# A change to a kernel

A Trainium2 kernel in raw Bass. Each change is traced through the code before it is run; then its result is given, and at the end why.

## The inputs

From the reference program:

~~~python
kernel_name = 'mk_adj_resnorm_d2_adj_512_050c91'
_drawn_inputs = setup_inputs
def setup_inputs(seed: int = 0):
    np.random.seed(seed)
    _w = jnp.asarray
    def _rec_inputs():
        import jax
        import jax.numpy as jnp
        _gk = jax.random.key(seed)
        x = -0.0002928 + 1 * jax.random.normal(jax.random.fold_in(_gk, 1), (3327, 512), jnp.float32)
        _a = jax.random.bernoulli(jax.random.fold_in(_gk, 2), 0.00961827, (3327, 3327))
        _af = _a.astype(jnp.float32)
        adj = _af
        return x, adj
    x, adj = _rec_inputs()
    def _L0_gnn_setup():
        import jax, jax.numpy as jnp
        import numpy as np
        N = 8192
        D = 512
        L = 2
        NEG_SLOPE = 0.01
        def _gat_layer(x, W, adj):
            proj = x @ W
            Wh, Ws = jnp.split(proj, 2, axis=-1)
            scores = Wh @ Ws.T
            a = jax.nn.softmax(scores, axis=-1) * adj
            out = a @ Wh
            out = out + x
            return jax.nn.leaky_relu(out, NEG_SLOPE)
        key = jax.random.key(seed)
        k1, k2, k3 = jax.random.split(key, 3)
        inputs = jax.random.normal(k1, (N, D), dtype=jnp.float32)
        adj = jax.random.randint(k2, (N, N), 0, 2).astype(jnp.float32)
        W_stack = jax.random.normal(k3, (L, D, 2 * D), dtype=jnp.float32) * (1.0 / np.sqrt(D))
        return {'inputs': inputs, 'adj': adj, 'W_stack': W_stack}
    _L0_gnn_all = _L0_gnn_setup()
    _L0_gnn_in = {k: v for k, v in _L0_gnn_all.items() if k in ('W_stack', )}
    del _L0_gnn_all
    def _L1_gnn_setup():
        import jax, jax.numpy as jnp
        import numpy as np
        def _bin_sign(v):
            return jnp.sign(v)
        def _bin_sign_z(v):
            return jnp.maximum(jnp.sign(v), 0.0)
        key = jax.random.key(seed)
        k1, k2, k3 = jax.random.split(key, 3)
        N, D_IN, D_OUT = (8192, 512, 512)
        x = jax.random.normal(k1, (N, D_IN), dtype=jnp.float32)
        support = jax.random.uniform(k2, (N, N), dtype=jnp.float32)
        weight = jax.random.normal(k3, (D_OUT, D_IN), dtype=jnp.float32)
        return {'x': x, 'support': support, 'weight': weight}
    _L1_gnn_all = _L1_gnn_setup()
    _L1_gnn_in = {k: v for k, v in _L1_gnn_all.items() if k in ('weight', )}
    del _L1_gnn_all
    return {
        "x": x,
        "adj": adj,
        "L0_gnn_W_stack": _L0_gnn_in["W_stack"],
        "L1_gnn_weight": _L1_gnn_in["weight"],
    }
def setup_inputs(seed=0):
    import zlib
    import numpy as np
    out = dict(_drawn_inputs(seed))
    spreads = {}
    factors = {}
    for name, (base, spread) in spreads.items():
        noise = np.random.default_rng([zlib.crc32(name.encode()), seed]).standard_normal(out[name].shape)
        drawn = base * np.exp(spread * noise) if base else spread * noise
        out[name] = jnp.asarray(drawn.astype(out[name].dtype))
    for name, factor in factors.items():
        out[name] = (out[name] * factor).astype(out[name].dtype)
    return out
~~~

## The kernel

This version passes the check below. Parts that the changes do not touch are left out, as marked.

~~~python
import math
from contextlib import ExitStack
import concourse.bass as bass
from concourse import mybir
from concourse.alu_op_type import AluOpType as ALU
ACT = mybir.ActivationFunctionType
F32 = mybir.dt.float32
F32R = mybir.dt.float32r
F16 = mybir.dt.float16
BF16 = mybir.dt.bfloat16
U16 = mybir.dt.uint16
U32 = mybir.dt.uint32
AX_X = mybir.AxisListType.X
REDUCE_MAX = bass.bass_isa.ReduceOp.max
P = 128
HI, LO = 0, 1
BANK = 512
# ... lines 18 to 64 left out
def build(nc, N, x, adj, adj_t, w_stack, weight, out):
    NP, D = x.shape
    T = NP // P
    DC = D // P
    J = T // 2
    LAYERS = w_stack.shape[0]
    assert T == 4 * WIDE + 2 and D == BANK
    with ExitStack() as whole:
        def sem(name):
            return whole.enter_context(nc.semaphore(name))
        def keep(name, shape, dt):
            return whole.enter_context(nc.sbuf_tensor(name, shape, dt))
        kept = {
# ... lines 78 to 80 left out
            "evict": keep("evict", [P, T], F32),
            "var_eps": keep("var_eps", [P, T], F32),
# ... lines 83 to 89 stand in the diff
            "exp_done", "masked", "probs_hi", "probs_split", "mixed", "accumulated", "x_used", "rows_done",
            "adj_checked", "pad_zeroed", "weight_loaded", "negative_made", "signs_made", "signs_turned",
            "above", "bits_turned", "sign_products", "products_kept")}
        sems.update({name: [sem(f"{name}{r}") for r in range(count)] for name, count in (
# ... lines 94 to 96 left out
        sems["q_ready"] = [[sem(f"q_ready{b}{n}") for n in range(3)] for b in (0, 1)]
        sems["probs_ready"] = [[sem(f"probs_ready{b}{u}") for u in (0, 1)] for b in range(LAG)]
        dram = {
            "out": out, "x_first": x, "adj": adj, "adj_t": adj_t, "w_stack": w_stack, "weight": weight,
            "x_mid": nc.dram_tensor("x_mid", [NP, D], F32, kind="Internal").ap(),
# ... lines 102 to 107 stand in the diff
            values_at = ceil_div(nc.sbuf_base, 32) * 32
            held = {
                "values": s.enter_context(nc.sbuf_tensor("values", [P, T, 2, D], F16)),
                "keys_t": s.enter_context(nc.sbuf_tensor("keys_t", [P, 2, 7, 2, 2 * WIDE * P], F16)),
                "keys_last": s.enter_context(nc.sbuf_tensor("keys_last", [P, 2, DC, 2 * P], F16)),
                "banks": s.enter_context(nc.psum_tensor("banks", [P, 8, BANK], F32)),
            }
            def small(name, shape, dt):
                return s.enter_context(nc.sbuf_tensor(name, shape, dt))
            def at(offset, name, shape, dt):
                return nc.alloc_sbuf_tensor_at(name, shape, dt, offset=ARENA + offset)
            projects = [project(nc, sems, layer, dram, kept, held, small, at, T, DC, D) for layer in range(LAYERS)]
            held["products_r"] = nc.alloc_sbuf_tensor_at("products_r", [P, T, D], F32R, offset=values_at)
            signs = {}
            binary = binary_layer(nc, sem, sems, LAYERS, dram, kept, held, small, at, signs, T, DC, D)
# ... lines 123 to 156 left out
SCALE, KEY_SCALE_INV2, NEG_INV2, OUT_SCALE, W_SCALE = 0, 1, 2, 3, 4
B12, B11, B21, B22, T1, T2, T3, T4 = range(8)
A11, A12, A21, A22, S1, S2, S3, S4 = range(8)
STEPS = 7
# ... lines 161 to 167 stand in the diff
    if layer == layers - 1 and pair == pairs - 1:
        return ()
    return (0, 2, 4, 5, 6) if layer == 0 and pair >= pairs - 4 else (0, 2, 4, 6)
def casts_of(layer, layers, pairs):
    return sum(len(cast_steps(layer, pair, layers, pairs)) for pair in range(pairs))
ARENA = 150496
AT_W16, AT_X16, AT_X_T, AT_Q_EVEN, AT_KB, AT_VB, AT_SUM_ROWS, AT_KEY_ROWS, AT_X_ROWS = (
# ... lines 175 to 180 stand in the diff
def project(nc, sems, layer, dram, kept, held, small, at, T, DC, D):
    norms2, row_scale, evict = (kept[n] for n in ("norms2", "row_scale", "evict"))
    scales = kept["scales"][:, layer]
    values, keys_t, keys_last, p_rows = (held[n] for n in ("values", "keys_t", "keys_last", "banks"))
# ... lines 185 to 188 left out
        sems[n] for n in ("w_loaded", "w_seen", "w_peak", "w_peak_all", "w_scale_ready", "w_hi", "w_split", "squared",
                          "norm_peak", "norm_all", "row_scale_ready", "evict_ready"))
    x_loaded, x_turned = sems["x_loaded"], sems["x_turned"]
    x_hi, x_lo, rows_made, rows_copied, keys_summed, queries_begun, queries_summed = (
        sems[n] for n in ("x_hi", "x_lo", "rows_made", "rows_copied", "keys_summed", "queries_begun",
                          "queries_summed"))
    keys_hi, keys_lo, values_hi, values_lo, sums_hi, sums_lo = (
        sems[n] for n in ("keys_hi", "keys_lo", "values_hi", "values_lo", "sums_hi", "sums_lo"))
    keys_turned, sums_stored = sems["keys_turned"], sems["sums_stored"]
    mixed, accumulated, scores_read, stored, adj_checked, masked = (
        sems[n] for n in ("mixed", "accumulated", "scores_read", "stored", "adj_checked", "masked"))
    W2 = w_stack.shape[2]
    H = D // 2
# ... lines 202 to 208 stand in the diff
    last_pair = J - 1
    w16 = at(AT_W16, f"w16_p{layer}", [P, 2, DC, W2], F16)
    x16 = at(AT_X16, f"x16_p{layer}", [P, X_RING, 2, D], F16)
    x_t = at(AT_X_T, f"x_t_p{layer}", [P, RING, 2 * DC, P], F16)
# ... lines 213 to 222 left out
    facts = small(f"facts_p{layer}", [P, 24], F32)
    roots = small(f"roots_p{layer}", [P, 2, T], F32)
# ... lines 225 to 227 left out
    if layer == 0:
# ... lines 229 to 234 stand in the diff
        g = first_tile + t
        return 16 * (g // RING + 1)
    def turn_sem(t):
        return x_turned[(first_tile + t) % RING]
# ... lines 239 to 246 left out
    def piece_of(k):
        return k // 2, slice(k % 2 * D, (k % 2 + 1) * D)
    def load_piece(sp, n):
        c, cols = piece_of(n % PIECES)
# ... lines 251 to 257 stand in the diff
        dve.reduce_max(facts[:, 12 + k:13 + k], w_piece[:], AX_X, apply_absolute_value=True).then_inc(w_seen, 1)
    def peak_of_pieces(dve):
        pieces = DC if layer == 0 else PIECES
        dve.wait_ge(w_seen, pieces if layer == 0 else DC + pieces)
        dve.reduce_max(facts[:, 0:1], facts[:, 12:12 + pieces], AX_X).then_inc(w_peak, 1)
# ... lines 263 to 268 stand in the diff
        chain.link(dve.tensor_scalar(facts[:, 2:3], facts[:, 1:2], LEAST_BOUND, None, ALU.max))
        chain.link(dve.reciprocal(facts[:, 3:4], facts[:, 2:3]))
        chain.link(dve.tensor_scalar(facts[:, 4:5], facts[:, 3:4], TOP, None, ALU.mult))
        dve.tensor_tensor(scales[:, W_SCALE:W_SCALE + 1].bitcast(U32), facts[:, 4:5].bitcast(U32),
                          exponent[:, 0:1], ALU.bitwise_and).then_inc(w_scale_ready, 1)
        dve.wait_ge(w_scale_ready, layer + 1)
    def piece_hi(act, k):
        c, cols = piece_of(k)
        act.wait_ge(piece_sem(PIECES + k), landed_piece(PIECES + k))
        act.wait_ge(w_scale_ready, layer + 1)
        act.activation(w16[:, HI, c, cols], w_piece[:], ACT.Copy,
# ... lines 280 to 286 stand in the diff
        bits = spare.bitcast(U32)
# ... lines 288 to 291 left out
    def scale_rows(dve, tiles):
        top_over_root(dve, row_scale[:, tiles], norms2[:, tiles], roots[:, 0, tiles]).then_inc(row_scale_ready, 1)
# ... lines 294 to 327 left out
    def turned(t):
# ... lines 329 to 334 stand in the diff
    def load_x(sp, i):
        if first_pair + i >= RING:
            sp.wait_ge(load_sem(i), landed_load(i) - 16)
        if layer > 0:
            last = (first_pair - 1) * STEPS + min(i // 2, WIDE)
            sp.wait_ge(mixed, 2 * last + 2)
            for u in (0, 1):
                sp.wait_ge(stored[u], 16 * (first_pair - J + i + 1))
        sp.dma_start(x_rows[:, 2 * i:2 * i + 2], pairs_in[i]).then_inc(load_sem(i), 16)
    def turn_x(sp, t):
        sp.wait_ge(x_lo, first_tile + t + 1)
        if t >= RING:
            sp.wait_ge(rows_made, 2 * (first_tile + t - RING + 1))
        sp.dma_start_transpose(turned(t),
                               x16[:, t % X_RING].rearrange("p h d -> p (h d)")).then_inc(turn_sem(t), 16)
# ... lines 350 to 382 left out
    def x_lo_half(dve, t):
        dve.wait_ge(row_scale_ready, row_scales(t))
        dve.wait_ge(x_hi, first_tile + t + 1)
        dve.scalar_tensor_tensor(out=x16[:, t % X_RING, LO], in0=x_rows[:, t],
                                 scalar=row_scale[:, t:t + 1], in1=x16[:, t % X_RING, HI],
                                 op0=ALU.mult, op1=ALU.subtract).then_inc(x_lo, 1)
# ... lines 389 to 443 left out
    def copy_rows(act, t, side):
# ... lines 445 to 453 left out
        else:
# ... lines 455 to 458 left out
            elif i == 0 and layer > 0:
                for u in (0, 1):
# ... lines 461 to 489 stand in the diff
            if i >= 3:
                turn_keys(sp, i - 3)
            if 2 * i >= RING:
# ... lines 493 to 508 left out
    def pool_program(pool):
# ... lines 510 to 523 left out
        pool.wait_ge(norm_peak, layer + 1)
        pool.partition_all_reduce(facts[:, 6:7], facts[:, 5:6], P, REDUCE_MAX).then_inc(norm_all, 1)
        for i in range(last_pair):
            sum_keys(i)
            end_query_sums(pool, i)
# ... lines 529 to 536 stand in the diff
            act.wait_ge(load_sem(t // 2), landed_load(t // 2))
            if n >= 8:
                act.wait_ge(squared, n - 7)
            act.activation(squares[:, n % 8], x_rows[:, t], ACT.Square,
                           accum_out=norms2[:, t:t + 1]).then_inc(squared, 1)
        if layer == 0:
            square_rows(0)
            square_rows(1)
# ... lines 545 to 552 stand in the diff
            for t in range(FIRST + 2, T, 2):
# ... lines 554 to 564 left out
    def dve_program(dve):
        chain.engine = dve
        def square_rows(t):
# ... lines 568 to 577 stand in the diff
            dve.reduce_max(facts[:, 12 + c:13 + c], w_raw[:, c], AX_X,
                           apply_absolute_value=True).then_inc(w_seen, 1)
        if layer == 0:
            dve.wait_ge(squared, 2)
            scale_rows(dve, slice(0, 2))
# ... lines 583 to 595 stand in the diff
            x_lo_half(dve, 2)
            square_rows(FIRST + 1)
            x_lo_half(dve, 3)
            for t in range(FIRST + 3, T, 2):
                square_rows(t)
            dve.wait_ge(squared, 2 + (T - FIRST) // 2)
# ... lines 602 to 611 left out
    def pe_program(pe):
        def make_rows(t, side):
            i, two = t // 2, t % 2
            if i >= 2:
                pe.wait_ge(rows_copied, 4 * (first_pair + i - 1))
# ... lines 617 to 626 stand in the diff
            last.then_inc(rows_made, 1)
        if layer > 0:
            pe.wait_ge(scores_read, first_pair * (4 * WIDE + 2))
# ... lines 630 to 633 left out
    return {"pool": pool_program, "act": act_program, "dve": dve_program, "pe": pe_program, "sp": sp_program,
            "sp_tail": sp_tail, "turn_last_keys": turn_last_keys, "store_last_sums": store_last_sums,
            "sum_last_queries": sum_last_queries, "last_rows": last_rows, "copy_rows": copy_rows,
            "keys_hi_half": keys_hi_half, "values_hi_half": values_hi_half, "sums_hi_half": sums_hi_half,
# ... lines 638 to 644 stand in the diff
def attend(nc, sems, layer, layers, dram, kept, held, small, at, now, ahead, binary, signs, N, T, DC, D):
    norms2, var_eps, adj_low = (kept[n] for n in ("norms2", "var_eps", "adj_low"))
    scales = kept["scales"][:, layer]
    values, keys_t, keys_last, banks = (held[n] for n in ("values", "keys_t", "keys_last", "banks"))
    adj, adj_t, adj_t16, s_rows, x_first = (dram[n] for n in ("adj", "adj_t", "adj_t16", "s_rows", "x_first"))
    last_layer = ahead is None
# ... lines 651 to 654 left out
     probs_split, mixed, accumulated, x_used, rows_done, adj_checked, pad_zeroed) = (
        sems[n] for n in ("products_made", "scores_copied", "scores_read", "shift_ready", "drop_ready", "drop_done",
                          "exp_done", "masked", "probs_hi", "probs_split", "mixed", "accumulated", "x_used",
                          "rows_done", "adj_checked", "pad_zeroed"))
    q_ready, adj_loaded, probs_ready = sems["q_ready"], sems["adj_loaded"], sems["probs_ready"]
    row_loaded, first_loaded, stored = (sems[n] for n in ("row_loaded", "first_loaded", "stored"))
    rows_made, rows_copied, queries_summed, keys_lo, values_lo, sums_lo, keys_turned, sums_stored = (
        sems[n] for n in ("rows_made", "rows_copied", "queries_summed", "keys_lo", "values_lo", "sums_lo",
                          "keys_turned", "sums_stored"))
    own, adj_cast = sems["attend_chain"][layer], sems["adj_cast"]
    products_stored = sems["products_stored"]
# ... lines 666 to 668 left out
        above, bits_turned, sign_products, products_kept = (
            sems[n] for n in ("above", "bits_turned", "sign_products", "products_kept"))
    J = T // 2
# ... lines 672 to 675 left out
    windows = J * STEPS
    passes = ((HI, HI), (HI, LO), (LO, HI))
    pieces = ahead["pieces"] if ahead else 0
    piece_windows = {}
# ... lines 680 to 701 left out
    def late_tiles(w, *after):
        for u, steps in enumerate(after):
            i = (w - steps) // STEPS - 1
            if 0 <= i < J and (w - steps) % STEPS == 0:
                yield 2 * i + u, u
# ... lines 707 to 783 left out
    def sp_program(sp):
# ... lines 785 to 806 left out
        def load_x(i):
            if i == 0:
                sp.wait_ge(values_lo, first_pair + J)
                sp.wait_ge(queries_summed, 2 * (first_pair + J))
            for u in (0, 1):
                if last_layer and i >= 1:
                    sp.wait_ge(x_used, used(i, 0))
                elif first_pair + i >= 1:
                    sp.wait_ge(stored[u], 16 * (first_pair + i))
                t = 2 * i + u
                sp.dma_start(x_rows[:, u], x_in[t * P:(t + 1) * P, :]).then_inc(row_loaded[u], 16)
# ... lines 818 to 836 left out
        for w in range(windows + STEPS + 2):
            i, step = pair_of(w), step_of(w)
            if 0 <= w - 1 < windows:
                turn_probs(w - 1, 0)
                if w < windows:
                    load_adj(w, 1)
# ... lines 843 to 848 stand in the diff
                now["turn_last_keys"](sp)
                if last_layer:
                    sp.wait_ge(rows_made, 2 * T * layers)
# ... lines 852 to 893 left out
    def sign_product(pe, t):
        if t == 0:
            pe.wait_ge(signs_turned, 16 * DC)
        elif t < binary["made_here"]:
            pe.wait_ge(products_kept, t)
        elif t < T - 2:
            pe.wait_ge(scores_read, reads_before(windows - 3 + t % 2) + 4)
        else:
            pe.wait_ge(products_kept, t - 1)
        pe.wait_ge(bits_turned, 16 * (t + 1))
        for c in range(DC):
            last = pe.matmul(sign_bank(t), bits_t[:, c, :], signs_t[:, c], start=(c == 0), stop=(c == DC - 1))
        last.then_inc(sign_products, 1)
    if last_layer:
        signs["sign_product"] = sign_product
    def pe_program(pe):
        def strassen(w, name, q_block, k_block, first):
            cols = slice(step_of(w) * 2 * P, (step_of(w) + 1) * 2 * P)
            for c in range(2):
                for n, (qh, kh) in enumerate(passes):
                    last = pe.matmul(bank(w, name), queries(pair_of(w), q_block, qh, c),
# ... lines 915 to 917 left out
            last.then_inc(products_made, 1)
        def plain(w, name, u):
            for c in range(DC):
                for n, (qh, kh) in enumerate(passes):
                    last = pe.matmul(bank(w, name), queries(pair_of(w), (A11, A12, A21, A22)[2 * u + c // 2], qh, c % 2),
                                     keys_last[:, kh, c, :],
# ... lines 924 to 931 stand in the diff
            if piece == 0:
                if w >= 1:
                    pe.wait_ge(accumulated, through(w - 1, u))
# ... lines 935 to 939 left out
            for j in range(piece * tiles // 2, (piece + 1) * tiles // 2):
                for n, (ph, vh) in enumerate(passes):
                    last = pe.matmul(out_bank(u), probs_t[:, turned_slot(w), u, ph * tiles + j, :],
# ... lines 943 to 956 left out
        for w in range(windows + LAG):
# ... lines 958 to 974 left out
                plain(w, SET_A, 0)
# ... lines 976 to 982 stand in the diff
                    for n in (1, 2):
# ... lines 984 to 995 left out
            for t, u in made_now:
                if t < binary["made_here"]:
# ... lines 998 to 1003 stand in the diff
                pe.wait_ge(scores_read, reads_before(w) + 2)
                strassen(w, SET_E, S4, B22 - 1, False)
    def act_program(act):
        def copy_scores(w, n):
# ... lines 1008 to 1010 left out
            act.wait_ge(products_made, products_before(w) + made)
# ... lines 1012 to 1036 left out
        def keep_product(t):
            act.wait_ge(sign_products, t + 1)
            if t < binary["made_here"]:
                act.wait_ge(stored[t % 2], 16 * (first_pair + t // 2 + 1))
                act.activation(product_rows[:, t % 2], out_bank(1), ACT.Copy).then_inc(products_kept, 1)
            else:
                act.wait_ge(products_made, products_before(windows - STEPS + 2))
                act.activation(binary["home"](t), sign_bank(t).rearrange("p (two n) -> p two n", two=2),
# ... lines 1045 to 1072 stand in the diff
                act.wait_ge(sums_stored, 16 * (first_pair + J))
            if ahead and pieces <= piece_windows.get(w - 1, -1):
                ahead["piece_hi"](act, piece_windows[w - 1] - pieces)
            if ahead and w == windows:
                for t in range(RING):
                    ahead["x_hi_half"](act, t)
# ... lines 1079 to 1087 stand in the diff
            for u in (0, 1):
                n = unit(w, u)
                pool.wait_ge(adj_loaded[n % ADJ_RING], 16 * (n // ADJ_RING + 1))
                pool.wait_ge(exp_done, n + 1)
                piece = row[:, slot(w), u, 0:width(w)]
                pool.tensor_tensor(piece, piece, adj_rows[:, n % ADJ_RING, 0:width(w)],
                                   ALU.mult).then_inc(masked, 1)
            if step_of(w) in cast_steps(layer, pair_of(w), layers, J):
# ... lines 1096 to 1103 stand in the diff
                pool.wait_ge(cast, 16 * casts_of(at_layer, layers, J))
    def dve_program(dve):
# ... lines 1106 to 1213 left out
        def make_signs(q):
            cols = slice(q * D, (q + 1) * D)
# ... lines 1216 to 1223 left out
        for w in range(windows + STEPS + 2):
# ... lines 1225 to 1228 left out
            if w < windows and wide(w):
# ... lines 1230 to 1243 stand in the diff
            for t, u in late_tiles(w, 5, 6) if last_layer else late_tiles(w, 4, 5):
                make_y(t // 2, u)
            if 0 <= w - 1 < windows:
# ... lines 1247 to 1250 left out
            if w < windows and wide(w):
                read_second(w)
            if w == 0:
# ... lines 1254 to 1262 stand in the diff
                make_signs(w - 6)
            if ahead:
                if piece_windows.get(w - 1, pieces) < pieces:
                    ahead["see_piece"](dve, piece_windows[w - 1])
                    if piece_windows[w - 1] == pieces - 1:
# ... lines 1268 to 1274 stand in the diff
                if 0 <= w - windows < RING:
                    ahead["x_lo_half"](dve, w - windows)
            if 0 <= w - LAG < windows:
                accumulate(w - LAG, 1)
    return {"sp": sp_program, "pool": pool_program, "act": act_program, "dve": dve_program, "pe": pe_program,
# ... lines 1280 to 1297 stand in the diff
    y_loaded, out_stored = ([sem(f"{n}{b}_b") for b in (0, 1)] for n in ("y_loaded", "out_stored"))
    adj16_loaded = [sem(f"adj16_loaded{r}_b") for r in range(ADJ16_RING)]
    LINKS = 5
    J = T // 2
# ... lines 1302 to 1305 left out
    units = 2 * layers * J * STEPS
    fragments = keys_t[:].rearrange("p h b c n -> p (h b c) n")
# ... lines 1308 to 1313 stand in the diff
    waited = small("waited_b", [P, 1], F32)
    adj_raw = at(AT_ADJ_RAW, "adj_raw_b", [P, T * P], F32)
    adj_hi = at(AT_ADJ_HI, "adj_hi_b", [P, T * P], F32R)
# ... lines 1317 to 1323 left out
    def adj16(t):
        r = t % ADJ16_RING
# ... lines 1326 to 1332 stand in the diff
        group = GROUPS[g]
        scores_past(sp, group.start // (HOMES // 2))
        for u in (0, 1):
            sp.wait_ge(products_stored[u], 16 * (group.stop // 2 + (group.stop % 2 if u == 0 else 0)))
# ... lines 1337 to 1339 left out
    def load_adj16(sp, t):
        r = t % ADJ16_RING
        if t < ADJ16_RING:
            scores_past(sp, 2 + r // 2)
            if t == 0:
                for layer in range(layers):
                    sp.wait_ge(adj_cast[layer], 16 * casts_of(layer, layers, J))
        else:
            sp.wait_ge(sums_done, t - ADJ16_RING + 1)
        sp.dma_start(adj16(t), adj_t16[t * P:(t + 1) * P, :].rearrange("p (r n) -> p r n", n=F)).then_inc(
# ... lines 1350 to 1361 stand in the diff
        with engine.If(low > 0):
            body()
    def sp_program(sp):
        def split_tiles():
            sp.wait_ge(rows_done, T)
# ... lines 1367 to 1376 left out
    def pe_program(pe):
# ... lines 1378 to 1383 left out
        def add_products(t, ks):
            for k in ks:
                if t < EARLY_TILES:
                    products_there(k)
                last = pe.matmul(out_bank(t).rearrange("p (two n) -> p two n", two=2),
# ... lines 1389 to 1391 left out
        def split_tiles():
            pe.wait_ge(products_wide, 1)
            for t, b in row_tiles(pe, T):
                pe.wait_ge(adj_lo_made, t + 1)
                pe.wait_ge(rows_done, T + t - 1 if from_tile(t, 2) else T)
                for k in range(T):
                    for half in (adj_hi, adj_lo):
                        last = pe.matmul(out_bank(b), half[:, k * P:(k + 1) * P], products_r[:, k, :],
                                         start=(k == 0 and half is adj_hi),
                                         stop=(k == T - 1 and half is adj_lo))
                last.then_inc(sums_done, 1)
# ... lines 1403 to 1416 stand in the diff
        def load_y(t, b):
            if fixed(t):
                act.wait_ge(stored[t % 2], 16 * ((layers - 1) * J + t // 2 + 1))
            else:
                act.wait_ge(stored[b], 16 * layers * J)
# ... lines 1422 to 1451 left out
    def dve_program(dve):
# ... lines 1453 to 1475 left out
        def split_tiles():
# ... lines 1477 to 1481 left out
            for k in range(T):
                last = dve.tensor_copy(products_r[:, k].rearrange("p (two n) -> p two n", two=2), home(k))
# ... lines 1484 to 1487 left out
        dve.wait_ge(roots, 1)
        dve.reciprocal(rstd[:], root[:]).then_inc(rstd_made, 1)
        dve.wait_ge(rstd_made, 1)
        for t in range(T):
            finish_tile(t, t % 2, out_bank(t), 0)
# ... lines 1493 to 1499 stand in the diff
    from concourse.bass_utils import run_bass_kernel_spmd
# ... lines 1501 to 1523 left out
~~~

## The check

Each version is built for the chip and then run in the instruction-level simulator with its race detector on. The run must end, and the outputs must be finite and agree with the reference within bounds. A version can fail by a data race, a semaphore race, a deadlock, NaN or inf, wrong values, a read of memory that it has not written, or a refusal by the build. The simulator fills memory that was never written with NaN and refuses most reads of bytes that still belong to an earlier tile.

## Change 1, to the kernel above

~~~diff
--- before.py
+++ after.py
@@ -83,7 +83,8 @@
             "adj_low": keep("adj_low", [P, 2 * J * STEPS], F32),
         }
         sems = {name: sem(name) for name in (
-            "w_seen", "w_peak", "w_peak_all", "w_scale_ready", "w_hi", "w_split", "squared", "norm_peak",
+            "w_seen", "w_peak", "w_peak_out", "w_peak_in", "w_peak_all", "w_scale_ready", "w_hi", "w_split", "squared",
+            "norm_peak",
             "norm_all", "row_scale_ready", "evict_ready", "x_hi", "x_lo", "rows_made", "rows_copied",
             "keys_summed", "queries_begun", "queries_summed", "keys_hi", "keys_lo", "values_hi", "values_lo",
             "sums_hi", "sums_lo", "sums_stored", "products_made", "scores_copied", "scores_read", "shift_ready", "drop_ready", "drop_done",
@@ -102,6 +103,7 @@
             "centred": nc.dram_tensor("centred", [NP, D], F32, kind="Internal").ap(),
             "adj_t16": nc.dram_tensor("adj_t16", list(adj_t.shape), BF16, kind="Internal").ap(),
             "products": nc.dram_tensor("products_kept", [NP, D], F16, kind="Internal").ap(),
+            "peak_row": nc.dram_tensor("peak_row", [P], F32, kind="Internal").ap(),
             "s_rows": nc.dram_tensor("s_rows", [J * P, 4 * D], F16, kind="Internal").ap(),
         }
         with ExitStack() as s:
@@ -161,7 +163,7 @@
 WIDE = 6
 LAG = 3
 RING, X_RING = 4, 3
-LAST_ROWS = 1
+LAST_ROWS = ((0, 1, 2, 3, 4), (4, 6, 7, 9, 10), (10, 12, 13, 15, 16))
 ADJ_RING, HALF_RING = 3, 3
 CAST_ROWS = 32
 def cast_steps(layer, pair, layers, pairs):
@@ -175,6 +177,7 @@
     0, 16384, 22528, 30720, 38912, 55296, 63488, 67584, 74752)
 AT_ADJ, AT_ROW, AT_Q_ODD, AT_HALVES, AT_W_PIECE, AT_PROBS_T, AT_ACC, AT_SQUARES = (
     AT_X16, AT_X_T, AT_KB, AT_KB + 8192, AT_KB + 14336, AT_VB, AT_KEY_ROWS, AT_KEY_ROWS + 4096)
+AT_PEAKS = AT_KEY_ROWS + 6144
 AT_LAST_KEYS, AT_LAST_SUMS = AT_W16 + 8192, AT_W16 + 12288
 AT_WEIGHT, AT_NEGATIVE, AT_SIGNS = AT_W16, AT_W16 + 8192, AT_W16 + 12288
 AT_SIGNS_T, AT_BITS, AT_BITS_T, AT_WORK = AT_W16, AT_W16 + 4096, AT_W16 + 5120, AT_W16 + 8192
@@ -202,7 +205,7 @@
     J = T // 2
     PIECES = W2 * DC // D
     FIRST = 4
-    LOADS_AHEAD = 8
+    LOADS_AHEAD = 11
     first_pair, first_tile = layer * J, layer * T
     earlier_units = 2 * first_pair * STEPS
     early = FIRST if layer == 0 else T - 2
@@ -229,6 +232,8 @@
         w_raw = keys_t[:].rearrange("p h b c n -> p (h b c n)")[:, 0:2 * DC * W2].bitcast(F32)
         w_raw = w_raw.rearrange("p (c n) -> p c n", n=W2)
     else:
+        peak_row, w_peak_out, w_peak_in = dram["peak_row"], sems["w_peak_out"], sems["w_peak_in"]
+        w_peaks = at(AT_PEAKS, f"w_peaks_p{layer}", [P, P], F32)
         w_piece = at(AT_W_PIECE, f"w_piece_p{layer}", [P, D], F32)
     chain = Chain(None, sems["project_chain"][layer])
     def landed_turn(t):
@@ -251,7 +256,7 @@
         if 1 <= n <= PIECES:
             sp.wait_ge(w_seen, DC + n)
         elif n > PIECES:
-            sp.wait_ge(w_split, DC + n - PIECES)
+            sp.wait_ge(w_split, 2 * DC + n - PIECES)
         sp.dma_start(w_piece[:], w_stack[layer, c * P:(c + 1) * P, cols]).then_inc(piece_sem(n), 16)
     def see_piece(dve, k):
         dve.wait_ge(piece_sem(k), landed_piece(k))
@@ -263,6 +268,17 @@
     def spread_w_peak(pool):
         pool.wait_ge(w_peak, layer + 1)
         pool.partition_all_reduce(facts[:, 1:2], facts[:, 0:1], P, REDUCE_MAX).then_inc(w_peak_all, 1)
+    def send_w_peak(sp):
+        sp.wait_ge(w_peak, layer + 1)
+        sp.dma_start(peak_row[:], facts[:, 0:1]).then_inc(w_peak_out, 16)
+    def fetch_w_peaks(sp):
+        sp.wait_ge(w_peak_out, 16)
+        for half in (HI, LO):
+            sp.wait_ge(keys_turned[half], 16 * layer * (J - 1))
+        sp.dma_start(w_peaks[:], peak_row.partition_broadcast(P)).then_inc(w_peak_in, 16)
+    def join_w_peaks(dve):
+        dve.wait_ge(w_peak_in, 16)
+        dve.reduce_max(facts[:, 1:2], w_peaks[:], AX_X).then_inc(w_peak_all, 1)
     def scale_w(dve):
         chain.link(dve.memset(exponent[:], EXPONENT_BITS))
         dve.wait_ge(w_peak_all, layer + 1)
@@ -280,7 +296,7 @@
                        scale=scales[:, W_SCALE:W_SCALE + 1]).then_inc(w_hi, 1)
     def piece_lo(dve, k):
         c, cols = piece_of(k)
-        dve.wait_ge(w_hi, DC + k + 1)
+        dve.wait_ge(w_hi, 2 * DC + k + 1)
         dve.scalar_tensor_tensor(out=w16[:, LO, c, cols], in0=w_piece[:], scalar=scales[:, W_SCALE:W_SCALE + 1],
                                  in1=w16[:, HI, c, cols], op0=ALU.mult, op1=ALU.subtract).then_inc(w_split, 1)
     def top_over_root(dve, out, squared_norms, spare):
@@ -329,6 +345,8 @@
         return x_t_last[:, t - T + 2] if t >= T - 2 else x_t[:, t % RING]
     def keys_made(i):
         return kb[:, 0, 0:4] if i == last_pair else kb[:, i % 2, B11:]
+    def cols_of(side):
+        return slice(D, 2 * D) if side == 0 else slice(0, D)
     def row_bank(t, side):
         i, two = t // 2, t % 2
         return p_rows[:, 3 + 4 * side if i == last_pair else 4 * (i % 2) + 2 * two + side]
@@ -461,29 +479,32 @@
                     act.wait_ge(stored[u], 16 * first_pair)
             into = va[i % 2][:, 2 * two:2 * two + 2]
         act.activation(into, bank, ACT.Copy, scale=evict[:, t:t + 1]).then_inc(rows_copied, 1)
-    def last_rows(pe, t, side, part):
-        if part == 0:
+    def last_rows(pe, k):
+        t, side, c = T - 2 + k // 8, k // 4 % 2, k % 4
+        if c == 0:
             pe.wait_ge(turn_sem(t), landed_turn(t))
             pe.wait_ge(rows_copied, 4 * (first_pair + last_pair - 1 + side) if t == T - 2
                        else 4 * (first_pair + last_pair) + 1 + side)
-        cols = slice(D, 2 * D) if side == 0 else slice(0, D)
-        for c in range(part * DC // 2, (part + 1) * DC // 2):
-            for n, (xh, wh) in enumerate(((HI, HI), (HI, LO), (LO, HI))):
-                last = pe.matmul(row_bank(t, side), turned(t)[:, xh * DC + c, :], w16[:, wh, c, cols],
-                                 start=(c == 0 and n == 0), stop=(c == DC - 1 and n == 2))
-        if part == 1:
+        for n, (xh, wh) in enumerate(((HI, HI), (HI, LO), (LO, HI))):
+            last = pe.matmul(row_bank(t, side), turned(t)[:, xh * DC + c, :], w16[:, wh, c, cols_of(side)],
+                             start=(c == 0 and n == 0), stop=(c == DC - 1 and n == 2))
+        if c == DC - 1:
             last.then_inc(rows_made, 1)
     def sp_program(sp, turn_first_queries):
         if layer == 0:
             load_x(sp, 0)
             for c in range(DC):
                 sp.dma_start(w_raw[:, c], w_stack[layer, c * P:(c + 1) * P, :]).then_inc(w_loaded[c], 16)
-            for i in range(1, LOADS_AHEAD):
+            load_x(sp, 1)
+            turn_x(sp, 0)
+            load_x(sp, 2)
+            turn_x(sp, 1)
+            for i in range(3, LOADS_AHEAD):
                 load_x(sp, i)
-            for t in range(RING):
-                turn_x(sp, t)
-                for i in range(LOADS_AHEAD + 2 * t, min(LOADS_AHEAD + 2 * t + 2, J)):
-                    load_x(sp, i)
+            turn_x(sp, 2)
+            for i in range(LOADS_AHEAD, J):
+                load_x(sp, i)
+            turn_x(sp, 3)
         else:
             load_x(sp, J - 1)
         for i in range(J):
@@ -529,8 +550,8 @@
     def sum_last_queries(pool):
         end_query_sums(pool, last_pair)
     def act_program(act):
-        def halve_w(c):
-            act.activation(w16[:, HI, c], w_raw[:, c], ACT.Copy,
+        def halve_w(c, cols):
+            act.activation(w16[:, HI, c, cols], w_raw[:, c, cols], ACT.Copy,
                            scale=scales[:, W_SCALE:W_SCALE + 1]).then_inc(w_hi, 1)
         def square_rows(t):
             n = t if t < 2 else 2 + (t - FIRST) // 2
@@ -545,8 +566,9 @@
             x_hi_half(act, 0)
             x_hi_half(act, 1)
             act.wait_ge(w_scale_ready, layer + 1)
-            for c in range(DC):
-                halve_w(c)
+            for side in (0, 1):
+                for c in range(DC):
+                    halve_w(c, cols_of(side))
             x_hi_half(act, 2)
             square_rows(FIRST)
             x_hi_half(act, 3)
@@ -568,10 +590,11 @@
             dve.wait_ge(load_sem(t // 2), landed_load(t // 2))
             chain.link(dve.tensor_tensor_reduce(dumped, x_rows[:, t], x_rows[:, t], 1.0, 0.0,
                                                 ALU.mult, ALU.add, norms2[:, t:t + 1]))
-        def lo_w(c):
-            dve.wait_ge(w_hi, c + 1)
-            dve.scalar_tensor_tensor(out=w16[:, LO, c], in0=w_raw[:, c],
-                                     scalar=scales[:, W_SCALE:W_SCALE + 1], in1=w16[:, HI, c],
+        def lo_w(c, side):
+            cols = cols_of(side)
+            dve.wait_ge(w_hi, DC * side + c + 1)
+            dve.scalar_tensor_tensor(out=w16[:, LO, c, cols], in0=w_raw[:, c, cols],
+                                     scalar=scales[:, W_SCALE:W_SCALE + 1], in1=w16[:, HI, c, cols],
                                      op0=ALU.mult, op1=ALU.subtract).then_inc(w_split, 1)
         def see_w(c):
             dve.wait_ge(w_loaded[c], 16)
@@ -583,13 +606,14 @@
             see_w(0)
             x_lo_half(dve, 0)
             see_w(1)
-            x_lo_half(dve, 1)
             see_w(2)
             see_w(3)
             peak_of_pieces(dve)
+            x_lo_half(dve, 1)
             scale_w(dve)
-            for c in range(DC):
-                lo_w(c)
+            for side in (0, 1):
+                for c in range(DC):
+                    lo_w(c, side)
             square_rows(2)
             square_rows(3)
             scale_rows(dve, slice(2, FIRST))
@@ -617,10 +641,12 @@
             elif layer > 0 and (two, side) == (1, 1):
                 pe.wait_ge(accumulated, earlier_units - 1 + i)
             out = row_bank(t, side)
-            cols = slice(D, 2 * D) if side == 0 else slice(0, D)
+            cols = cols_of(side)
             for c in range(DC):
-                if t == 0 and side == 0:
-                    pe.wait_ge(w_split, c + 1 if layer == 0 else DC + PIECES)
+                if t == 0 and layer == 0:
+                    pe.wait_ge(w_split, DC * side + c + 1)
+                elif t == 0 and side == 0:
+                    pe.wait_ge(w_split, 2 * DC + PIECES)
                 for n, (xh, wh) in enumerate(((HI, HI), (HI, LO), (LO, HI))):
                     last = pe.matmul(out, x_t[:, t % RING, xh * DC + c, :], w16[:, wh, c, cols],
                                      start=(c == 0 and n == 0), stop=(c == DC - 1 and n == 2))
@@ -638,7 +664,7 @@
             "keys_lo_half": keys_lo_half, "values_lo_half": values_lo_half, "sums_lo_half": sums_lo_half,
             "begin_query_sums": begin_query_sums, "x_turned_of_slot": x_turned_of_slot,
             "load_piece": load_piece, "see_piece": see_piece, "peak_of_pieces": peak_of_pieces,
-            "spread_w_peak": spread_w_peak, "scale_w": scale_w, "piece_hi": piece_hi, "piece_lo": piece_lo,
+            "send_w_peak": send_w_peak, "fetch_w_peaks": fetch_w_peaks, "join_w_peaks": join_w_peaks, "scale_w": scale_w, "piece_hi": piece_hi, "piece_lo": piece_lo,
             "scale_early_rows": scale_early_rows, "load_x": load_x, "turn_x": turn_x, "x_hi_half": x_hi_half,
             "x_lo_half": x_lo_half, "pieces": PIECES, "chain": chain}
 SET_A, SET_B, SET_E = 0, 1, 2
@@ -843,6 +869,12 @@
                 turn_probs(w - 1, 1)
                 if w + 1 < windows:
                     load_adj(w + 1, 0)
+            if ahead and piece_windows.get(w - 3, -1) == pieces - 1:
+                ahead["send_w_peak"](sp)
+            if ahead and piece_windows.get(w - 5, -1) == pieces - 1:
+                ahead["fetch_w_peaks"](sp)
+            if last_layer and w == 5:
+                binary["gather_low_bits"](sp)
             if w in piece_windows:
                 ahead["load_piece"](sp, piece_windows[w])
             if w == 3:
@@ -924,8 +956,9 @@
                                      start=(c == 0 and n == 0), stop=(c == DC - 1 and n == 2))
             last.then_inc(products_made, 1)
         def mix(w, u, piece):
-            if LAST_ROWS <= w + LAG < LAST_ROWS + 2:
-                now["last_rows"](pe, T - 2 + w + LAG - LAST_ROWS, u, piece)
+            if w + LAG < LAG:
+                for k in range(*LAST_ROWS[w + LAG][2 * u + piece:2 * u + piece + 2]):
+                    now["last_rows"](pe, k)
             if not 0 <= w < windows:
                 return
             tiles = key_tiles(w)
@@ -976,7 +1009,7 @@
             for t, u in made_now:
                 if t < binary["made_here"]:
                     pe.wait_ge(accumulated, through(w - LAG - 1, 1))
-                sign_product(pe, t)
+                    sign_product(pe, t)
             mix(w - LAG, 0, 0)
             if w < windows and wide(w):
                 if step == 0:
@@ -998,6 +1031,9 @@
                     pe.wait_ge(products_kept, t + 1)
             mix(w - LAG, 1, 0)
             mix(w - LAG, 1, 1)
+            for t, u in made_now:
+                if t >= binary["made_here"]:
+                    sign_product(pe, t)
             if w < windows and wide(w):
                 pe.wait_ge(scores_copied, copies_before(w) + 3)
                 strassen(w, SET_A, A22, T4 - 1, False)
@@ -1045,28 +1081,32 @@
                                ACT.Copy).then_inc(products_kept, 1)
         for w in range(windows + STEPS + 2):
             copy_scores(w, 0)
-            for t, u in late_tiles(w, 7, 8) if last_layer else ():
-                keep_product(t)
+            if last_layer and w < windows:
+                for t, u in late_tiles(w, 7, 8):
+                    keep_product(t)
             if 0 <= w - 1 < windows:
                 exps(w - 1)
             copy_scores(w, 1)
             if w == 0:
                 now["keys_hi_half"](act, J - 2)
-            if LAST_ROWS <= w < LAST_ROWS + 2:
-                now["copy_rows"](act, T - 2 + w - LAST_ROWS, 0)
+            if w == 2:
+                now["copy_rows"](act, T - 1, 0)
             if 0 <= w - 1 < windows:
                 halve(w - 1, 0)
                 halve(w - 1, 1)
             copy_scores(w, 2)
             if w == 0:
                 now["sums_hi_half"](act, J - 2)
-            if LAST_ROWS <= w < LAST_ROWS + 2:
-                now["copy_rows"](act, T - 2 + w - LAST_ROWS, 1)
-            if w == LAST_ROWS + 1:
+            if w < LAG:
+                now["copy_rows"](act, T - 2 + w // 2, (w + 1) // 2)
+            if w == 2:
                 now["keys_hi_half"](act, J - 1)
-            if w == LAST_ROWS + 2:
+            if w == 3:
                 now["values_hi_half"](act, J - 1)
                 now["sums_hi_half"](act, J - 1)
+            if last_layer and w >= windows:
+                for t, u in late_tiles(w, 7, 8):
+                    keep_product(t)
             if ahead and w == STEPS:
                 for half in (HI, LO):
                     act.wait_ge(keys_turned[half], 16 * (layer + 1) * (J + 1))
@@ -1079,9 +1119,7 @@
     def pool_program(pool):
         casts = sum(casts_of(before, layers, J) for before in range(layer))
         for w in range(windows):
-            if last_layer and w == 3:
-                binary["spread_low_bits"](pool)
-            if w == LAST_ROWS + 1:
+            if w == 2:
                 now["sum_last_queries"](pool)
             if step_of(w) == WIDE and valid(w) < width(w):
                 pool.wait_ge(pad_zeroed, first_pair + pair_of(w) + 1)
@@ -1096,8 +1134,6 @@
                 n, casts = casts, casts + 1
                 pool.dma_start(adj_t16[n * CAST_ROWS:(n + 1) * CAST_ROWS, :],
                                adj_t[n * CAST_ROWS:(n + 1) * CAST_ROWS, :]).then_inc(adj_cast[layer], 16)
-            if ahead and piece_windows.get(w - 2, -1) == pieces - 1:
-                ahead["spread_w_peak"](pool)
         if last_layer:
             assert casts * CAST_ROWS == T * P
             for at_layer, cast in enumerate(adj_cast):
@@ -1230,14 +1266,14 @@
                 read_first(w)
             if w == 0:
                 now["keys_lo_half"](dve, J - 2)
-            if w == LAST_ROWS + 2:
+            if w == 3:
                 now["begin_query_sums"](dve, J - 1)
             if not last_layer and 0 <= w - 1 < windows:
                 check_adj(w - 1, 0)
                 check_adj(w - 1, 1)
             if last_layer and w == 2:
                 binary["find_low_bits"](dve)
-            if last_layer and w == 5:
+            if last_layer and w == 8:
                 binary["note_low_bits"](dve)
             if i >= 1 and step == 3 and i <= J:
                 add_rows(i - 1)
@@ -1254,9 +1290,9 @@
                 now["sums_lo_half"](dve, J - 2)
             if 0 <= w - 1 < windows:
                 split(w - 1, 1)
-            if w == LAST_ROWS + 2:
+            if w == 3:
                 now["keys_lo_half"](dve, J - 1)
-            if w == LAST_ROWS + 3:
+            if w == 4:
                 now["values_lo_half"](dve, J - 1)
                 now["sums_lo_half"](dve, J - 1)
             if last_layer and 0 <= w - 6 < DC:
@@ -1268,7 +1304,8 @@
                         ahead["peak_of_pieces"](dve)
                 elif w - 1 in piece_windows:
                     ahead["piece_lo"](dve, piece_windows[w - 1] - pieces)
-                if piece_windows.get(w - 3, -1) == pieces - 1:
+                if piece_windows.get(w - 7, -1) == pieces - 1:
+                    ahead["join_w_peaks"](dve)
                     ahead["scale_w"](dve)
                 if w == windows - 2:
                     ahead["scale_early_rows"](dve)
@@ -1280,18 +1317,18 @@
             "turn_first_queries": turn_first_queries}
 AT_Y_IN, AT_WORK_B, AT_Y_ROWS = AT_W16 + 12288, AT_Q_EVEN, AT_Q_EVEN + 4096
 AT_ADJ_RAW, AT_ADJ_HI, AT_ADJ_LO = AT_KB, AT_KB + 13312, AT_KB + 26624
-ADJ16_RING, OUT_RING, EARLY_TILES = 8, 4, 4
+ADJ16_RING, OUT_RING, EARLY_TILES = 8, 6, 5
 def binary_layer(nc, sem, sems, layers, dram, kept, held, small, at, signs, T, DC, D):
     var_eps, adj_low = kept["var_eps"], kept["adj_low"]
     products_r, keys_t, banks = (held[n] for n in ("products_r", "keys_t", "banks"))
     centred, products_in, adj_t, adj_t16, out = (dram[n] for n in ("centred", "products", "adj_t", "adj_t16", "out"))
-    above, products_made, products_kept, scores_read, accumulated, stored, products_stored, adj_cast = (
+    above, products_made, products_kept, scores_read, accumulated, stored, products_stored, adj_cast, keys_turned = (
         sems[n] for n in ("above", "products_made", "products_kept", "scores_read", "accumulated", "stored",
-                          "products_stored", "adj_cast"))
-    names = ("roots", "rstd_made", "low_bits_found", "low_bits_max",
+                          "products_stored", "adj_cast", "keys_turned"))
+    names = ("roots", "rstd_made", "low_bits_found", "low_bits_gathered", "low_bits_max",
              "low_bits_ready", "adj_hi_made", "adj_lo_made", "sums_done", "var_made", "std_made",
              "rows_done", "dve_chain", "products_wide", "adj_loaded")
-    (roots, rstd_made, low_bits_found, low_bits_max,
+    (roots, rstd_made, low_bits_found, low_bits_gathered, low_bits_max,
      low_bits_ready, adj_hi_made, adj_lo_made, sums_done, var_made, std_made,
      rows_done, own, products_wide, adj_loaded) = (sem(f"{n}_b") for n in names)
     products_loaded = [sem(f"products_loaded{i}_b") for i in range(3)]
@@ -1308,6 +1345,7 @@
     root = small("root_b", [P, T], F32)
     rstd = small("rstd_b", [P, T], F32)
     flag = small("flag_b", [P, 2], F32)
+    low_row = at(AT_PEAKS, "low_row_b", [P, P], F32)
     has_low = small("has_low_b", [P, 1], mybir.dt.int32)
     stats = small("stats_b", [P, 2, 8], F32)
     std = small("std_b", [P, 2, 4], F32)
@@ -1326,7 +1364,7 @@
         at_row, step = T // 2 * (r % 2), 2 + r // 2
         return fragments[:, at_row:at_row + T // 2, step * F:(step + 1) * F].bitcast(BF16)
     def out_bank(t):
-        return banks[:, (0, 1, 4, 5)[t % OUT_RING]]
+        return banks[:, (0, 1, 4, 5, 3, 7)[t % OUT_RING]]
     def scores_past(sp, step):
         sp.wait_ge(products_made, (layers * J - 1) * (7 * WIDE + 2) + 7 * (step + 1))
     def load_products(sp, g):
@@ -1350,12 +1388,16 @@
             adj16_loaded[r], 16)
     def find_low_bits(dve):
         dve.reduce_max(flag[:, 0:1], adj_low[:], AX_X).then_inc(low_bits_found, 1)
-    def spread_low_bits(pool):
-        pool.wait_ge(low_bits_found, 1)
-        pool.partition_all_reduce(flag[:, 1:2], flag[:, 0:1], P, REDUCE_MAX).then_inc(low_bits_max, 1)
+    def gather_low_bits(sp):
+        sp.wait_ge(low_bits_found, 1)
+        for turned in keys_turned:
+            sp.wait_ge(turned, 16 * (layers * (J + 1) - 2))
+        sp.dma_start(low_row[0:1], flag[:, 0:1]).then_inc(low_bits_gathered, 16)
     def note_low_bits(dve):
+        dve.wait_ge(low_bits_gathered, 16)
+        dve.reduce_max(flag[0:1, 1:2], low_row[0:1], AX_X).then_inc(low_bits_max, 1)
         dve.wait_ge(low_bits_max, 1)
-        dve.tensor_copy(has_low[:], flag[:, 1:2]).then_inc(low_bits_ready, 1)
+        dve.tensor_copy(has_low[0:1], flag[0:1, 1:2]).then_inc(low_bits_ready, 1)
     def if_low_bits(engine, body):
         engine.wait_ge(low_bits_ready, 1)
         low = engine.value_load(has_low[0:1, 0:1], min_val=0, max_val=LOW_BITS)
@@ -1403,14 +1445,17 @@
         pe.wait_ge(scores_read, layers * J * (4 * WIDE + 2))
         for t in range(EARLY_TILES):
             pe.wait_ge(adj16_loaded[t], 16)
+            if t == 4:
+                pe.wait_ge(accumulated, units)
             add_products(t, range(T - 2))
-            if t in (1, 2):
-                signs["sign_product"](pe, T - 3 + t)
+            if t in (2, 3):
+                signs["sign_product"](pe, T - 4 + t)
         for t in range(EARLY_TILES):
             add_products(t, (T - 2, T - 1)).then_inc(sums_done, 1)
         for t in range(EARLY_TILES, T):
             pe.wait_ge(adj16_loaded[t % ADJ16_RING], 16 * (t // ADJ16_RING + 1))
-            pe.wait_ge(rows_done, t - OUT_RING + 1)
+            if t >= OUT_RING:
+                pe.wait_ge(rows_done, t - OUT_RING + 1)
             add_products(t, range(T)).then_inc(sums_done, 1)
         if_low_bits(pe, split_tiles)
     def act_program(act):
@@ -1493,7 +1538,7 @@
         if_low_bits(dve, split_tiles)
     return {"sp": sp_program, "pe": pe_program, "act": act_program, "dve": dve_program, "home": home,
             "made_here": MADE_HERE, "load_products": load_products, "load_adj16": load_adj16,
-            "find_low_bits": find_low_bits, "spread_low_bits": spread_low_bits, "note_low_bits": note_low_bits}
+            "find_low_bits": find_low_bits, "gather_low_bits": gather_low_bits, "note_low_bits": note_low_bits}
 def kernel(x, adj, L0_gnn_W_stack, L1_gnn_weight):
     import numpy as np
     import concourse.bacc as bacc
~~~

### Trace

1. Hunks in order.
- Semaphores `w_peak_out` and `w_peak_in` are added, and DRAM `peak_row` [128].
- `LAST_ROWS` becomes a table of k ranges.
- `AT_PEAKS` is set to AT_KEY_ROWS + 6144.
- `LOADS_AHEAD` goes from 8 to 11.
- Layer 1 gets `w_peaks`. The `w_hi` and `w_split` counts gain DC.
- `send_w_peak`, `fetch_w_peaks` and `join_w_peaks` are added.
- `last_rows` takes one k. The SP load/turn order of layer 0 changes, and weights are halved by side.
- `x_lo_half(dve, 1)` moves. PE waits `w_split` per side.
- SP in attend calls send, fetch and `gather_low_bits`. `mix`, late `sign_product`, `copy_rows` and `keep_product` move.
- Pool loses two `partition_all_reduce` calls. DVE notes low bits at w == 8 and scales weights at w-7.
- In the binary layer OUT_RING becomes 6 (banks 3 and 7 added), EARLY_TILES becomes 5, and the low-bit path goes through `low_row`.

2. Numbers: T = 26, J = 13, DC = 4, PIECES = 8, windows = 91, layers = 2.

3. Does the table cover each k once? At w=0 the calls give 0; 1; 2; 3. At w=1 they give 4,5; 6; 7,8; 9. At w=2 they give 10,11; 12; 13,14; 15. All sixteen appear once, in order. k = 3, 7, 11, 15 raise `rows_made`. ACT copies (24,0) at w=0, (24,1) at w=1, then (25,0) and (25,1) at w=2, which is the same order.

4. Can PE and ACT block each other there? k=0 needs `rows_copied` 4*(first_pair+11), which frees bank 3 from pair 10. k=4 needs 4*(first_pair+12), which frees bank 7 from pair 11. k=8, in w=1, needs one more: the copy of (24,0) at the end of ACT's w=0. k=12, in w=2, needs the copy ACT makes at w=1. k=11 is finished in the first `mix` call of w=2, before the place where ACT copies (25,0). No cycle shows. The destination waits inside `copy_rows` are partly left out.

5. Weight counts. Layer 0 now makes 8 `w_hi` and 8 `w_split` increments, sides in the order 0 then 1. PE waits `DC * side + c + 1`: 1..4 for side 0, 5..8 for side 1. Both use `cols_of(side)`, so the half waited for is the half read. Layer 1 adds 8, so `2 * DC + PIECES` = 16. Load n=9 waits `w_split` 9, which is piece 0's low half. The counts close.

6. Does layer 0's SP order deadlock? SP issues load 0, the four weight chunks, load 1, then waits `x_lo` 1. That needs only load 0 and chunk 0. `turn_x(sp, 1)` needs `x_lo` 2, which DVE makes after four `see_w`; all those loads are issued. DVE's `square_rows(2)` and `(3)` need load 1, issued before turn 0. `x_lo_half(dve, 2)` needs ACT's `x_hi_half(act, 2)`, which follows all eight halves and DVE's row scale. Slot 0 of X_RING, reused by t=3, needs turn 0, already issued. DVE squares 7..25 after `x_lo_half(dve, 3)`, and loads 11 and 12 precede turn 3. No cycle.

7. Where does `AT_PEAKS` lie? AT_KEY_ROWS is 67584 and AT_X_ROWS 74752, a gap of 7168. The accumulator takes 4096, and the step to AT_PEAKS leaves 2048 for `squares`. `w_peaks` takes bytes 6144 to 6656 of the gap, which is inside it. Its old owner is the key-row area, read by the key transposes. `fetch_w_peaks` waits 16*12 on each `keys_turned`. ACT's wait `16 * (layer + 1) * (J + 1)` gives 14 per layer, so 12 leaves out the two last-key turns, and those have their own place, `AT_LAST_KEYS`.

8. Can the two last turns fill that count early? The Trainium skill's DMA page warns that increments of several DMAs in flight mix on one semaphore. For fetch, ACT at w == STEPS has already waited for all 224. The peak can exist only once eight pieces are seen, and the piece windows are left out. If the eighth is after window 7, the full count came first. For `gather_low_bits` at w=5 the wait is 16*26 = 416, and `turn_last_keys` was issued at w=3 with up to 448 possible. Whether another wait has by then proved pair 11 turned lies in lines left out. This stays an open risk.

9. The peak's path: DVE makes `w_peak` at piece window + 1, SP sends at +3 and fetches at +5, DVE joins at +7. Each waits on the one before. `peak_row` is read only after `w_peak_out` 16. `w_peak_all` reaches 2 by the DVE increment, layer 0's Pool having made the first. A later join must still precede piece 8's `piece_hi`; DVE does `piece_lo` before the join in one iteration. If piece 8's window is at most six after piece 7's, this hangs. The table is left out, so the point is not decided.

10. DMA operands: [128,1] to a DRAM row of 128, and [128,1] to `low_row[0:1]` of [1,128]. Counts agree at 128 elements, and DMA may cross partitions. Only partition 0 of `low_row`, `flag[:, 1]` and `has_low` is written, and only `has_low[0:1, 0:1]` is read. `find_low_bits` writes all 128 flags first. DVE waits `low_bits_max` between its reduce and copy, as the Vector page requires for a same-engine read. Whether the builder takes the differing shapes is unseen.

11. Binary banks: tiles 0..5 use banks 0, 1, 4, 5, 3, 7. Is bank 3 free for tile 4? PE waits `accumulated` >= `units`, so DVE has read every mixed output. Tile 5 on bank 7 comes later on PE and inherits that wait. At t=6, `rows_done` 1 means tile 0 finished with bank 0; at t=25, 20 means tile 19 did, and 25-6 = 19. The ring closes.

12. Sign products: t=2 and 3 give T-2 and T-1, each once. In their first loop the five early tiles read only k up to 23, so none waits for them there. `keep_product` for t=24 and 25 falls at w=98 and 99, inside range(100). For t=22 and 23 it falls at 91 and 92, where ACT now does it after `halve(90)`, which does not need them. Their products follow `mix` on PE, with the `scores_read` wait still in front.

13. Weighing: every visible count, ring and order closes. The riskiest new access is the DMA into the key-row area: its two `keys_turned` waits close it if the last-key turns cannot fill the count. Next is the join moved to +7 against the unseen piece table. Neither is shown to fail, so the forecast is a pass with moderate confidence.

Verdict before the run: it passes the check (chance of passing: 64 in 100).

### Result

The version passed the check. It also gave the right result on a Trainium2 chip.

## Why change 1 passed

A near version deadlocked:

~~~text
DeadlockException: Deadlock detected!
simulate(): machine quiescent with 54 timeline(s) still parked — deadlock:
  core 0 I-131: parked on SemWait { wait: SyncWait { sync_type: semaphore, id: 155, ant_name: Some("x_loaded0"), wait_mode: sem_ge_imm, wait_value: Some(48), wait_reg: None }, receive_overhead_ns: 0 }
  core 0 I-17897: parked on SemWait { wait: SyncWait { sync_type: semaphore, id: 162, ant_name: Some("x_turned3"), wait_mode: sem_ge_imm, wait_value: Some(16), wait_reg: None }, receive_overhead_ns: 29 }
~~~

From that version to this one:

~~~diff
--- before.py
+++ after.py
@@ -206,5 +206,5 @@
     PIECES = W2 * DC // D
     FIRST = 4
-    LOADS_AHEAD = 8
+    LOADS_AHEAD = 11
     first_pair, first_tile = layer * J, layer * T
     earlier_units = 2 * first_pair * STEPS
@@ -502,8 +502,8 @@
             for i in range(3, LOADS_AHEAD):
                 load_x(sp, i)
-            for t in range(2, RING):
-                turn_x(sp, t)
-                for i in range(LOADS_AHEAD + 2 * t, min(LOADS_AHEAD + 2 * t + 2, J)):
-                    load_x(sp, i)
+            turn_x(sp, 2)
+            for i in range(LOADS_AHEAD, J):
+                load_x(sp, i)
+            turn_x(sp, 3)
         else:
             load_x(sp, J - 1)
~~~

The riskiest place is layer 0's load order on SP. All thirteen pairs must be loaded, and `load_x` makes each load from `RING` = 4 on wait for the landing on its semaphore, `landed_load(i) - 16`. Here load 0, then 1 and 2, then `range(3, LOADS_AHEAD)` gives 3 to 10, and `for i in range(LOADS_AHEAD, J)` gives 11 and 12. No pair is missing.

The near version kept `for t in range(2, RING)` with loads from `LOADS_AHEAD + 2 * t`, a formula made for t starting at 0. With 8 ahead it issued 3 to 7, then at t = 2 only load 12, and nothing at t = 3. Loads 8 to 11 were dropped. Load 12 needs `x_loaded0` at 48, which only load 8 could bring: loads 0 and 4 give 32. The wait at I-131 has this semaphore and value; it is likely SP's, though DVE's `square_rows(17)`, which waits for the dropped load 8, would park on the same 48. SP never reaches `turn_x(sp, 3)`, so `x_turned3` stays below 16, and I-17897, likely PE, parks on it.

Raising `LOADS_AHEAD` to 11 alone would still drop 11 and 12 (not run); the second hunk is the real cure. The rule, from the code and confirmed by the message, is that a skipped load starves the next wait on its semaphore.

The trace in hindsight. The forecast was right. Step 6 decided the part the near version broke: it placed loads 11 and 12 before turn 3, but it did not list loads 3 to 10 or test the ring wait in `load_x`, so it closed the hang only in part. Steps 4, 8 and 9 rested on left-out lines. The pass settles the open doubts for this run: the piece windows leave room for the join at +7, and the `keys_turned` waits of 192 and 416 raise no race in the simulator. Step 10's doubt about the differing DMA shapes is settled too, since the build took them.

To carry over. When a loop that issues loads between other steps is unrolled or its start is moved, list every index that is still issued, and then check each ring semaphore's wait against the loads that feed it.
